# A change to a kernel

A Trainium2 kernel in raw Bass. Each change is traced through the code before it is run; then its result is given, and at the end why.

## The inputs

From the reference program:

~~~python
kernel_name = 'mk_xattn_ffn_d4_seqx_r8_f9d2dc'
~~~

The reference program's inputs, by name, type and shape:

~~~text
x: float32 [16, 128, 256]
ctx_2048: float32 [16, 128, 256]
fside_S2_0: float32 [128]
mask_SxS2_bc0: bool [128, 128]
mask_BxS2_bk0: bool [16, 128]
L0_xattn_Wq: float32 [256, 256]
L0_xattn_bq: float32 [256]
L0_xattn_Wk: float32 [64, 256]
L0_xattn_bk: float32 [64]
L0_xattn_Wv: float32 [64, 256]
L0_xattn_bv: float32 [64]
L0_xattn_Wo: float32 [256, 256]
L0_xattn_bo: float32 [256]
L0_ffn_w_gate: float32 [1024, 256]
L0_ffn_w_up: float32 [1024, 256]
L0_ffn_w_down: float32 [256, 1024]
L1_xattn_k: float32 [16, 256]
L1_ffn_w_norm: float32 [256]
L1_ffn_w_router: float32 [256, 32]
L1_ffn_w_gate: float32 [32, 256, 176]
L1_ffn_w_up: float32 [32, 256, 176]
L1_ffn_w_down: float32 [32, 176, 256]
L1_ffn_sw_gate: float32 [256, 704]
L1_ffn_sw_up: float32 [256, 704]
L1_ffn_sw_down: float32 [704, 256]
L1_ffn_w_shared_gate: float32 [256, 1]
L2_xattn_Wq: float32 [256, 256]
L2_xattn_Wk: float32 [64, 256]
L2_xattn_Wv: float32 [64, 256]
L2_xattn_Wfc: float32 [256, 256]
L2_xattn_bfc: float32 [256]
L2_ffn_Wr: float32 [16, 256]
L2_ffn_bias: float32 [16]
L2_ffn_Wg: float32 [16, 256, 128]
L2_ffn_Wu: float32 [16, 256, 128]
L2_ffn_Wd: float32 [16, 128, 256]
L2_ffn_sWg: float32 [256, 128]
L2_ffn_sWu: float32 [256, 128]
L2_ffn_sWd: float32 [128, 256]
L3_ffn_gate_kernel: float32 [256, 8]
L3_ffn_wi_0: float32 [8, 256, 256]
L3_ffn_wi_1: float32 [8, 256, 256]
L3_ffn_wo: float32 [8, 256, 256]
~~~

## The kernel

This version passes the check below. Parts that the changes do not touch are left out, as marked.

~~~python
import itertools
from contextlib import ExitStack, contextmanager
import numpy as np
import concourse.bass as bass
from concourse import mybir
P = 128
B = 16
T = B * P
D = 256
KC = D // P
H, HD = 32, 8
G = 8
# ... lines 13 to 63 left out
def after(t, n):
    return not isinstance(t, int) or t >= n
def ahead(t, n, total=B):
    return not isinstance(t, int) or t + n < total
EPS_Q = float(np.float32(1e-5))
FF = 1024
NF = FF // P
# ... lines 71 to 78 left out
class Core:
    def __init__(self, nc, ctx, dram):
# ... lines 81 to 108 left out
        self.ffn_raw = [self.sb(f"ffn_raw{n}", [P, KC * FF], F32, self.early) for n in range(3)]
        self.had = self.sb("had_matrix", [P, P], F32, self.early)
        self.w_int = [self.sb(f"w_int{n}", [P, KC * FF], BF16, self.early) for n in range(3)]
        self.w_sum = self.sb("w_sum", [P, 6], F32, self.early)
        self.w_all = self.sb("w_all", [P, P, 6], F32, self.early)
        self.w_mean, self.w_scale = (self.sb(n, [P, 3], F32, self.early) for n in ("w_mean", "w_scale"))
# ... lines 115 to 128 left out
    def sb(self, name, shape, dt=F32, ctx=None):
        return (ctx or self.ctx).enter_context(self.nc.sbuf_tensor(name, shape, dt))
# ... lines 131 to 166 left out
def normalise(dve, core, out, b):
    return dve.tensor_scalar(out, core.xt(b), core.stats[:, bass.ds(b, 1), 0], core.rstd[:, bass.ds(b, 1)],
                             ALU.subtract, ALU.mult)
# ... lines 170 to 173 left out
def load_inputs(core):
    nc, dram = core.nc, core.dram
    with core.stage() as st:
# ... lines 177 to 202 left out
        def _(act):
            act.wait_ge(s["kv_put"], 1)
            act.activation(a["kvT0"][:, :], ps_kv[:, 0:P], ACT.Identity, bias=a["bias_kv"][:, :]).then_inc(s["kv_done"], 1)
# ... lines 206 to 237 left out
def load_ahead(core, sp, b):
    if b < 3:
        for half in range(2):
            sp.dma_start(core.ffn_raw[b][:, half * FF:half * FF + FF],
                         core.dram[("l0f_wg", "l0f_wu", "l0f_wd")[b]][:, half * FF:half * FF + FF]).then_inc(core.ffn_in[b], 16)
# ... lines 243 to 251 left out
def hold_experts(core, name, ctx):
    E, FE = EXPERTS[name]
    FCH = min(FE, P)
    core.experts[name] = (core.sb(f"{name}_w_gu_all", [P, E * KC * 2 * FE], F32, ctx),
                          core.sb(f"{name}_w_d_all", [FCH, E * (FE // FCH) * D], F32, ctx))
def load_experts(core, sp, name):
    w_gu_all, w_d_all = core.experts[name]
    E = EXPERTS[name][0]
# ... lines 260 to 263 left out
def gqa_attention(core, name, w, masked):
    nc, dram = core.nc, core.dram
    with core.stage() as st:
        held_sb, held_sem = (core.first_sb, core.first_sem) if masked else (core.second_sb, core.second_sem)
        def sb(n, shape, dt=F32):
            if n in held_sb:
                return held_sb[n]
            return core.sb(f"{name}_{n}", shape, dt, st)
# ... lines 272 to 284 left out
        xn = sb("xn", [P, D])
# ... lines 286 to 302 left out
        (w_in, const_done, mask_done, xn_done, xnT_put, xnT_done, q_put, q_done, kv_put, kv_done, k_out,
         k_spread, v_put, v_done, s_put, max_done, exp_done, t_put, t_done_v, t_done_a, pv_put, o_done, r_put, attn_done,
         a_put, a_done, y_put, y_read, rstd_done) = (sem(n) for n in (
             "w_in", "const_done", "mask_done", "xn_done", "xnT_put", "xnT_done", "q_put", "q_done",
# ... lines 307 to 330 left out
        def _(sp):
# ... lines 332 to 345 left out
            def turn(b, u):
                keep_k(b, u)
                if ahead(b, 2):
# ... lines 349 to 377 left out
        def _(pool):
# ... lines 379 to 382 left out
            for u in range(2):
                pool.memset(v_aug[u][:, :], 0.0).then_inc(const_done, 1)
            pool.wait_ge(const_done, 2)
            for u in range(2):
                pool.memset(v_places(u)[:, :, :, HD], 1.0).then_inc(const_done, 1)
# ... lines 388 to 399 left out
            def quantise(step):
# ... lines 401 to 405 left out
                if part == 0:
                    pool.tensor_scalar(raw, raw, core.w_scale[:, n:n + 1], MAGIC, ALU.mult, ALU.add)
                elif part == 1:
                    pool.tensor_scalar(raw, raw, MAGIC + 1.0, MAGIC - 1.0, ALU.min, ALU.max)
                else:
                    pool.tensor_scalar(core.w_int[n][:, :], raw, -MAGIC, 1.0, ALU.add, ALU.mult)
# ... lines 412 to 424 left out
        def _(dve):
            def sum_weights(n, half):
                dve.wait_ge(core.ffn_in[n], 16 * (half + 1))
                dve.tensor_reduce(core.w_sum[:, 2 * n + half:2 * n + half + 1], core.ffn_raw[n][:, half * FF:half * FF + FF],
                                  AX.X, ALU.add, apply_absolute_value=True).then_inc(sum_done, 1)
            def mean_weights():
                dve.wait_ge(core.sums_in, 16)
                dve.tensor_reduce(core.w_mean[:, :], core.w_all[:, :, :].rearrange("p q (n h) -> p n q h", h=2), AX.XY, ALU.add)
            def scale_weights():
                dve.drain()
                dve.tensor_scalar(core.w_mean[:, :], core.w_mean[:, :], 1.0 / (D * FF), 1e-5, ALU.mult, ALU.max)
                dve.drain()
                dve.reciprocal(core.w_scale[:, :], core.w_mean[:, :]).then_inc(scale_done, 1)
            def xn_of(b):
# ... lines 439 to 441 left out
                normalise(dve, core, xn[:, :], b).then_inc(xn_done, 1)
# ... lines 443 to 454 left out
            def weigh(b, u):
                dve.wait_ge(r_put, b + 1)
                o = ps_o[:, :].rearrange("p (h e) -> p h e", h=H)
                dve.reciprocal(recip[:, :], o[:, :, HD])
# ... lines 459 to 481 left out
            def batch(b, u):
                if ahead(b, 2):
# ... lines 484 to 549 left out
        def _(act):
            def copy_xnT(b):
# ... lines 552 to 556 left out
                act.activation(xnT[:, :, :].rearrange("p c t -> p (c t)"), ps_io[:, 0:D], ACT.Copy)\
                    .then_inc(xnT_done, 1)
            def copy_kv(b, u):
# ... lines 560 to 563 left out
                if masked:
                    act.activation(kvT[u][:, :], ps_io[:, D:D + P], ACT.Identity, bias=bias_kv[:, :]).then_inc(kv_done, 1)
                else:
                    act.activation(kvT[u][:, :], ps_io[:, D:D + P], ACT.Copy).then_inc(kv_done, 1)
            def copy_q(b, u):
# ... lines 569 to 571 left out
                for c in range(KC):
                    src = ps_io[:, D + c * P:D + c * P + P]
                    if masked:
                        act.activation(qT[u][:, c, :], src, ACT.Identity, bias=bias_q[:, c:c + 1]).then_inc(q_done, 1)
                    else:
                        act.activation(qT[u][:, c, :], src, ACT.Copy).then_inc(q_done, 1)
            def copy_v(b, u):
# ... lines 579 to 581 left out
                act.activation(v_places(u)[:, :, :, 0:HD],
                               ps_io[:, 0:G * HD].rearrange("p (c j d) -> p c j d", c=KC, j=4), ACT.Copy).then_inc(v_done, 1)
            def exps(b, c):
                for j in range(4):
# ... lines 586 to 589 left out
                    for r in range(R):
                        last = act.activation(prob[4 * c + j][:, r * P:r * P + P], ps_s[j][:, r * P:r * P + P], ACT.Exp,
                                              bias=neg_max[:, j, r:r + 1])
                    last.then_inc(exp_done, 1)
            def copy_probT(b, c, j):
# ... lines 595 to 599 left out
                act.activation(probT[4 * c + j][:, :], ps_t[j % 2][:, :], ACT.Copy).then_inc(t_done_a, 1)
            def copy_o(b):
# ... lines 602 to 604 left out
                act.activation(o_sb[:, :], ps_o[:, :], ACT.Copy).then_inc(o_done, 1)
            def batch(b, u):
                exps(b, 0)
                if ahead(b, 1):
# ... lines 609 to 615 left out
                if ahead(b, 2):
# ... lines 617 to 620 left out
            act.wait_ge(const_done, 4)
# ... lines 622 to 631 left out
        def _(pe):
            def turn_xn(b):
# ... lines 634 to 642 left out
                for c in range(KC):
                    last = pe.transpose(ps_io[:, c * P:c * P + P], xn[:, c * P:c * P + P], core.ident[:, :])
# ... lines 645 to 710 left out
            def turn_attn(b, u):
                pe.wait_ge(attn_done, b + 1)
                if ahead(b, 2):
# ... lines 714 to 727 left out
            def batch(b, u):
# ... lines 729 to 738 left out
                if ahead(b, 1):
# ... lines 740 to 753 left out
                if ahead(b, 1):
                    masks(b + 1, 0, 1 - u, 0)
                if ahead(b, 2):
# ... lines 757 to 759 left out
                if ahead(b, 1):
# ... lines 761 to 763 left out
                if ahead(b, 1):
# ... lines 765 to 767 left out
                if ahead(b, 1):
# ... lines 769 to 792 left out
def channel_attention(core, name):
    nc, dram = core.nc, core.dram
    CH, CD = 8, 16
    with core.stage() as st:
        def sb(n, shape, dt=F32):
            return core.sb(f"{name}_{n}", shape, dt, st)
# ... lines 799 to 802 left out
        xn, shift = [sb(f"xn{u}", [P, D]) for u in range(2)], sb("shift", [P, B])
# ... lines 804 to 819 left out
        (const_done, combined, var_done, q_spread, v_done, s_put, max_done, exp_done, t_put, t_done_v, t_done_a, pv_put, o_done,
         r_put, attn_done, a_put, x_done) = (sem(n) for n in (
             "const_done", "combined", "var_done", "q_spread", "v_done", "s_put", "max_done", "exp_done", "t_put",
# ... lines 823 to 843 left out
        def _(pool):
            for u in range(2):
                pool.memset(v_aug[u][:, :, :, :], 0.0).then_inc(const_done, 1)
            pool.wait_ge(const_done, 2)
            for u in range(2):
                pool.memset(v_aug[u][:, :, :, CD], 1.0).then_inc(const_done, 1)
            pool.memset(eps_pair[:, 0:1], 0.0).then_inc(const_done, 1)
            pool.memset(eps_pair[:, 1:2], LN_EPS).then_inc(const_done, 1)
# ... lines 852 to 876 left out
            def spread(b, u):
                if b >= READY:
                    find_rstd(b, b + 1)
                pool.tensor_scalar(xn[u][:, :], core.xt(b), core.rstd[:, b:b + 1], shift[:, b:b + 1], ALU.mult, ALU.add)
# ... lines 881 to 883 left out
                pool.tensor_tensor(q_head[u][:, :, :], xn[u][:, :].unsqueeze(1).broadcast_to([P, 2, D]),
# ... lines 885 to 900 left out
        def _(dve):
# ... lines 902 to 918 left out
            def weigh(b, u, c):
                dve.wait_ge(r_put, b * 2 + c + 1)
                o = ps_o[:, :].rearrange("p (m h e) -> p m h e", m=2, h=4)
                dve.reciprocal(recip[:, :, :], o[:, :, :, CD])
# ... lines 923 to 948 left out
            def batch(b, u):
                look = after(b, READY - 2) and ahead(b, 2)
# ... lines 951 to 962 left out
            dve.wait_ge(const_done, 6)
# ... lines 964 to 976 left out
        def _(act):
            def values(b, u):
# ... lines 979 to 981 left out
                act.activation(v_aug[u][:, :, :, 0:CD], ctxT[u][:, :, :].rearrange("p c (h d) -> p c h d", h=CH),
                               ACT.Copy).then_inc(v_done, 1)
            def exps(b, c, j):
# ... lines 985 to 988 left out
                for m in range(2):
                    last = act.activation(prob[4 * c + j][:, m * D:m * D + D], ps_s[j][:, m * D:m * D + D], ACT.Exp,
                                          bias=neg_max[:, j, m:m + 1])
                last.then_inc(exp_done, 1)
            def copy_probT(b, c, j):
# ... lines 994 to 996 left out
                act.activation(probT[4 * c + j][:, :], ps_t[j % 2][:, :], ACT.Copy).then_inc(t_done_a, 1)
            def copy_o(b, c):
# ... lines 999 to 1001 left out
                act.activation(o_sb[c][:, :], ps_o[:, :], ACT.Copy).then_inc(o_done, 1)
            def batch(b, u):
                for c in range(2):
# ... lines 1005 to 1015 left out
                    if c == 1 and ahead(b, 1):
                        values(b + 1, 1 - u)
            act.wait_ge(const_done, 6)
# ... lines 1019 to 1033 left out
                        if m == 0 and (c or after(b, 1)):
                            pe.wait_ge(exp_done, b * CH + 4 * c + j - 3)
                        mm = pe.matmul(ps_s[j][:, m * D:m * D + D], q_head[u][rows, c, m * P:m * P + P], ctx[u][rows, :],
                                       start=True, stop=True)
                        if m:
                            mm.then_inc(s_put, 1)
            def turn_prob(b, c, j):
                n = b * CH + 4 * c + j
                pe.wait_ge(exp_done, n + 1)
                if c or j >= 2 or after(b, 1):
                    pe.wait_ge((t_done_a, t_done_v)[j % 2], b * 4 + 2 * c + j // 2)
                for m in range(2):
                    for k in range(2):
                        last = pe.transpose(ps_t[j % 2][:, k * D + m * P:k * D + m * P + P],
                                            prob[4 * c + j][:, m * D + k * P:m * D + k * P + P], core.ident[:, :])
                last.then_inc(t_put, 1)
            def weigh_values(b, c, u):
                pe.wait_ge(t_done_a, b * 4 + 2 * c + 2)
                pe.wait_ge(t_done_v, b * 4 + 2 * c + 2)
                if c == 0:
                    pe.wait_ge(v_done, b + 1)
                if c or after(b, 1):
                    pe.wait_ge(attn_done, b * 2 + c)
                for k in range(2):
                    for j in range(4):
                        last = pe.matmul(ps_o[32 * j:32 * j + 32, :], v_aug[u][:, k, 2 * j + c, :],
                                         probT[4 * c + j][:, k * D:k * D + D], start=(k == 0), stop=(k == 1))
                last.then_inc(pv_put, 1)
            def turn_o(b, c):
                pe.wait_ge(o_done, b * 2 + c + 1)
                for m in range(2):
                    last = pe.transpose(ps_o[:, m * P:m * P + P], o_sb[c][:, m * P:m * P + P], core.ident[:, :])
                last.then_inc(r_put, 1)
            def turn_attn(b, u):
                pe.wait_ge(attn_done, b * 2 + 2)
                if after(b, 1):
                    pe.wait_ge(x_done, b)
                for m in range(2):
                    last = pe.transpose(ps_out[:, m * P:m * P + P], attn[u][:, m, :], core.ident[:, :])
                last.then_inc(a_put, 1)
            def batch(b, u):
                scores(b, 0, u)
                if after(b, 2):
                    turn_o(b - 2, 1)
                if after(b, 1):
                    turn_prob(b - 1, 1, 0)
                    turn_prob(b - 1, 1, 1)
                    weigh_values(b - 1, 0, 1 - u)
                    turn_prob(b - 1, 1, 2)
                    turn_prob(b - 1, 1, 3)
                if after(b, 2):
                    turn_attn(b - 2, u)
                scores(b, 1, u)
                if after(b, 1):
                    turn_o(b - 1, 0)
                turn_prob(b, 0, 0)
                turn_prob(b, 0, 1)
                if after(b, 1):
                    weigh_values(b - 1, 1, 1 - u)
                turn_prob(b, 0, 2)
                turn_prob(b, 0, 3)
            over_tiles(pe, batch)
            turn_o(B - 2, 1)
            for j in range(4):
                turn_prob(B - 1, 1, j)
            weigh_values(B - 1, 0, 1)
            turn_attn(B - 2, 0)
            turn_o(B - 1, 0)
            weigh_values(B - 1, 1, 1)
            turn_o(B - 1, 1)
            turn_attn(B - 1, 1)
MAGIC = 1.5 * 2.0 ** 23
def hadamard_ffn(core, name):
    nc, dram = core.nc, core.dram
    with core.stage() as st:
        def sb(n, shape, dt=F32):
            return core.sb(f"{name}_{n}", shape, dt, st)
        def sem(n):
            return core.sem(f"{name}_{n}", st)
        wq, w_mean = core.w_int, core.w_mean
# ... lines 1114 to 1120 stand in the diff
        xq = sb("xq", [P, D], BF16)
        xqT = [sb(f"xqT{u}", [P, KC, P], BF16) for u in range(2)]
        a_max, a_rec = [sb(f"a_max{u}", [P, 1]) for u in range(2)], sb("a_rec", [P, 1])
        deq = [sb(f"deq{u}", [P, 2]) for u in range(2)]
        b_max, b_rec = sb("b_max", [P, 1]), sb("b_rec", [P, 1])
        b_deq = [sb(f"b_deq{u}", [P, 1]) for u in range(2)]
        gate = sb("gate", [P, FF])
        prod = [sb(f"prod{u}", [P, FF]) for u in range(2)]
# ... lines 1129 to 1135 stand in the diff
        ps_u = core.ps(f"{name}_ps_u", [P, FF], F32, st)
        ps_t = core.ps(f"{name}_ps_t", [P, W4], F32, st)
        ps_q = core.ps(f"{name}_ps_q", [P, W4], F32, st)
        ps_f = core.ps(f"{name}_ps_f", [P, FF], F32, st)
        ps_hqT = ps_q[:, 0:D].bitcast(BF16)
        ps_xqT = ps_q[:, 0:P].bitcast(BF16)
        ps_y = ps_q[:, D:2 * D]
        (const_done, xq_done, deq_done, xqT_put, xqT_done, gate_put,
         up_put, silu_done, prod_done, mixed_done, mixT_put, mixT_done, had_put, b_scale, round_done, hq_done,
         hqT_put, hqT_done, y_put, x_done) = (sem(n) for n in (
             "const_done", "xq_done", "deq_done", "xqT_put",
             "xqT_done", "gate_put", "up_put", "silu_done", "prod_done", "mixed_done", "mixT_put", "mixT_done",
             "had_put", "b_scale", "round_done", "hq_done", "hqT_put", "hqT_done", "y_put", "x_done"))
        rstd_done, shift_done, normed, x_scaled, x_rounded = (sem(n) for n in (
            "rstd_done", "shift_done", "normed", "x_scaled", "x_rounded"))
        zeroed = sem("zeroed")
        block = st.enter_context(nc.Block())
        @block.sync
        def _(sp):
            sp.wait_ge(zeroed, 1)
            sp.dma_start(core.results[:, :].rearrange("(n p) d -> p n d", p=P),
                         core.zeros[:, :].unsqueeze(1).broadcast_to([P, 4 * B + 1, D])).then_inc(core.cleared, 16)
        @block.gpsimd
# ... lines 1159 to 1165 stand in the diff
                    pool.wait_ge(mixT_put, t - 1)
                for n, (src, dst) in enumerate(((prod[u], fly), (fly, prod[u]), (prod[u], mixed[u]))):
                    v, o = (m[:, :].rearrange("p (a two c) -> p a two c", two=2, c=P << n) for m in (src, dst))
                    if n:
                        pool.drain()
                    pool.tensor_tensor(o[:, :, 0, :], v[:, :, 0, :], v[:, :, 1, :], ALU.add)
                    last = pool.tensor_tensor(o[:, :, 1, :], v[:, :, 0, :], v[:, :, 1, :], ALU.subtract)
                last.then_inc(mixed_done, 1)
            over_tiles(pool, butterflies)
        @block.vector
        def _(dve):
            def shifts(lo, hi):
                dve.scalar_tensor_tensor(out=shift[:, lo:hi], in0=core.stats[:, lo:hi, 0], scalar=-1.0, in1=core.rstd[:, lo:hi],
                                         op0=ALU.mult, op1=ALU.mult).then_inc(shift_done, 1)
            def measure_x(t, u):
                dve.wait_ge(normed, t + 1)
                dve.tensor_reduce(a_max[u][:, :], xn[u][:, :], AX.X, ALU.max, apply_absolute_value=True)
                dve.drain()
# ... lines 1184 to 1196 stand in the diff
                if after(t, 2):
                    dve.wait_ge(mixed_done, t - 1)
                dve.scalar_tensor_tensor(out=prod[u][:, :], in0=ps_u[:, :], scalar=deq[u][:, 1:2], in1=gate[:, :],
                                         op0=ALU.mult, op1=ALU.mult).then_inc(prod_done, 1)
            def scale_h(t, u):
                dve.wait_ge(had_put, t + 1)
                dve.tensor_reduce(b_max[:, :], ps_f[:, :], AX.X, ALU.max, apply_absolute_value=True)
                dve.drain()
                dve.tensor_scalar(b_max[:, :], b_max[:, :], 32 * EPS_Q, 1.0 / 128, ALU.max, ALU.mult)
                dve.drain()
                dve.tensor_scalar(b_deq[u][:, :], b_max[:, :], w_mean[:, 2:3], 1.0 / 32, ALU.mult, ALU.mult)
                dve.reciprocal(b_rec[:, :], b_max[:, :]).then_inc(b_scale, 1)
            def quantise_h(t):
# ... lines 1210 to 1216 stand in the diff
                                         op0=ALU.mult, op1=ALU.add).then_inc(x_done, 1)
# ... lines 1218 to 1225 stand in the diff
                if ahead(t, 4):
                    measure_x(t + 4, u)
                if after(t, 1):
                    add_to_x(t - 1, 1 - u)
                quantise_h(t)
# ... lines 1231 to 1244 stand in the diff
            finish_rows(dve, core, 0, B - 1)
            add_to_x(B - 1, 1)
            finish_rows(dve, core, B - 1, B)
        @block.scalar
        def _(act):
            def norm(t, u):
                act.activation(xn[u][:, :], core.xt(t), ACT.Identity, bias=shift[:, bass.ds(t, 1)],
# ... lines 1252 to 1269 stand in the diff
            def copy_mixedT(t, half):
                act.wait_ge(mixT_put, 2 * t + half + 1)
                if after(t, 1) and half == 0:
                    act.wait_ge(had_put, t)
# ... lines 1274 to 1282 stand in the diff
                if after(t, 1) and half == 0:
                    act.wait_ge(y_put, t)
                act.activation(hqT[:, half * W4:half * W4 + W4], ps_hqT, ACT.Copy).then_inc(hqT_done, 1)
            def tile(t, u):
                copy_mixedT(t, 0)
                copy_mixedT(t, 1)
                if ahead(t, 2):
                    silu(t + 2, u)
                if after(t, 1):
                    copy_hqT(t - 1, 0)
                    copy_hqT(t - 1, 1)
                if ahead(t, 3):
                    copy_xqT(t + 3, 1 - u)
                round_h(t)
                if ahead(t, 4):
# ... lines 1298 to 1320 stand in the diff
        @block.tensor
        def _(pe):
            def turn_xq(t, u):
                pe.wait_ge(xq_done, t + 1)
                if after(t, 1):
                    pe.wait_ge(xqT_done, t)
                if after(t, 4):
                    pe.wait_ge(hqT_done, 2 * t - 6)
                for c in range(KC):
                    last = pe.transpose(ps_xqT[:, c * P:c * P + P], xq[:, c * P:c * P + P], core.identb[:, :])
                last.then_inc(xqT_put, 1)
            def gate_up(t, u, which):
                if which == 0:
                    pe.wait_ge(xqT_done, t + 1)
                for ps, w, free, put in ((ps_g, gate_w, silu_done, gate_put), (ps_u, up_w, prod_done, up_put))[which:which + 1]:
                    if after(t, 1):
                        pe.wait_ge(free, t)
                    for h in range(2):
                        for c in range(KC):
                            last = pe.matmul(ps[:, h * W4:h * W4 + W4], xqT[u][:, c, :], w[:, c, h * W4:h * W4 + W4],
                                             start=(c == 0), stop=(c == KC - 1))
                    last.then_inc(put, 1)
            def turn_mixed(t, u, half):
                if half == 0:
                    pe.wait_ge(mixed_done, t + 1)
                if half or after(t, 1):
                    pe.wait_ge(mixT_done, 2 * t + half)
                for c in range(half * NF // 2, (half + 1) * NF // 2):
                    at = (c % (NF // 2)) * P
                    last = pe.transpose(ps_t[:, at:at + P], mixed[u][:, c * P:c * P + P], core.ident[:, :])
                last.then_inc(mixT_put, 1)
            def transform(t, half):
# ... lines 1353 to 1359 stand in the diff
                    last.then_inc(had_put, 1)
            def turn_hq(t, half):
                if half == 0:
                    pe.wait_ge(hq_done, t + 1)
                    if after(t, 1):
                        pe.wait_ge(x_done, t)
                    if ahead(t, 3):
                        pe.wait_ge(xqT_done, t + 4)
                else:
                    pe.wait_ge(hqT_done, 2 * t + 1)
                for c in range(NF // 2):
                    at = half * W4 + c * P
                    last = pe.transpose(ps_hqT[:, c * P:c * P + P], hq[:, at:at + P], core.identb[:, :])
                last.then_inc(hqT_put, 1)
            def down(t):
                pe.wait_ge(hqT_done, 2 * t + 2)
                if ahead(t, 4):
                    pe.wait_ge(xqT_done, t + 5)
                for c in range(NF):
                    last = pe.matmul(ps_y, hqT[:, c * P:c * P + P], down_w[:, c, :], start=(c == 0), stop=(c == NF - 1))
                last.then_inc(y_put, 1)
            def tile(t, u):
                for half in range(2):
                    turn_mixed(t, u, half)
                    if ahead(t, 2):
                        gate_up(t + 2, u, half)
                for half in range(2):
                    transform(t, half)
                    if after(t, 1):
                        turn_hq(t - 1, half)
                if ahead(t, 3):
                    turn_xq(t + 3, 1 - u)
                if after(t, 1):
                    down(t - 1)
            pe.wait_ge(core.had_in, 16)
            turn_xq(0, 0)
            turn_xq(1, 1)
            gate_up(0, 0, 0)
            gate_up(0, 0, 1)
            turn_xq(2, 0)
            gate_up(1, 1, 0)
            gate_up(1, 1, 1)
            over_long_pipe(pe, tile)
            turn_hq(B - 1, 0)
            turn_hq(B - 1, 1)
            down(B - 1)
def gated_long_conv(core, name):
    nc, dram = core.nc, core.dram
    NH, N8 = 16, 8
    COLS = B * N8 * N8
    with core.stage() as st:
        def sb(n, shape, dt=F32, c=st):
            return core.sb(f"{name}_{n}", shape, dt, c)
        def sem(n):
            return core.sem(f"{name}_{n}", st)
        ctxT, taps = core.ctxT, core.taps
        vT = sb("vT", [P, KC, B, P])
        outT = sb("outT", [P, KC, B, P])
        (xn_done, xnT_put, xnT_done, kv_done, tap_done, y_put, z_done, fold_done, gated, sum_put, skipped,
         out_put, x_done) = (sem(n) for n in (
             "xn_done", "xnT_put", "xnT_done", "kv_done", "tap_done", "y_put", "z_done", "fold_done",
             "gated", "sum_put", "skipped", "out_put", "x_done"))
        ctx_in = [sem(f"ctx_in{r}") for r in range(RING)]
        rstd_done, shift_done, weighed = (sem(n) for n in ("rstd_done", "shift_done", "weighed"))
        with ExitStack() as ph:
            xn = [sb(f"xn{u}", [P, D], F32, ph) for u in range(2)]
            ctx = [sb(f"ctx{r}", [P, D], F32, ph) for r in range(RING)]
            part = [sb(f"part{u}", [P, D], F32, ph) for u in range(2)]
            skip_row = [sb(f"skip_row{u}", [P, D], F32, ph) for u in range(2)]
            shift = sb("shift", [P, B], F32, ph)
            ps = [core.ps(f"{name}_ps_x{u}", [P, W4], F32, ph) for u in range(2)]
            ps_sum = [core.ps(f"{name}_ps_sum{u}", [P, W4], F32, ph) for u in range(2)]
            block = ph.enter_context(nc.Block())
            @block.sync
            def _(sp):
                def load(b, r):
                    if after(b, RING):
                        sp.wait_ge(weighed, b - (RING - 1))
                    sp.dma_start(ctx[r][:, :], dram["ctx"][bass.ds(b, 1)].rearrange("a p d -> p (a d)"))\
                      .then_inc(ctx_in[r], 16)
# ... lines 1440 to 1448 left out
            def _(dve):
# ... lines 1450 to 1455 left out
                def gate(b, r):
# ... lines 1457 to 1461 left out
                    dve.scalar_tensor_tensor(out=part[u][:, :], in0=xn[u][:, :], scalar=core.skip[:, :],
# ... lines 1463 to 1470 left out
                def tile(b, r):
                    if ahead(b, 1):
# ... lines 1473 to 1479 left out
            def _(act):
                def norm(b):
# ... lines 1482 to 1485 left out
                    act.activation(xn[u][:, :], core.xt(b), ACT.Identity, bias=shift[:, b:b + 1],
                                   scale=core.rstd[:, b:b + 1]).then_inc(xn_done, 1)
                def copy_xnT(b):
                    act.wait_ge(xnT_put, b + 1)
                    act.activation(vT[:, :, b, :], ps[b % 2][:, 0:D].rearrange("p (c t) -> p c t", c=KC), ACT.Copy)\
# ... lines 1491 to 1501 left out
            def _(pe):
                def turn(b, u):
# ... lines 1504 to 1506 left out
                    for c in range(KC):
                        last = pe.transpose(ps[u][:, c * P:c * P + P], xn[u][:, c * P:c * P + P], core.ident[:, :])
# ... lines 1509 to 1519 left out
        with ExitStack() as ph:
# ... lines 1521 to 1538 left out
            def _(act):
                act.wait_ge(core.conv_in, 16 * (KC + 3))
                def stage(h, u):
                    if after(h, 2):
                        act.wait_ge(y_put, h * 2 - 2)
                    act.activation(tap[u][:, :], taps[:, bass.ds(h, 1), :].rearrange("p a l -> p (a l)"), ACT.Copy)\
# ... lines 1545 to 1601 left out
def moe_ffn(core, name, E, K, FE, capacity=None, shared=0, rms=False, biased=False, renorm=False, top_softmax=False,
# ... lines 1603 to 1613 left out
    with core.stage() as st:
        def sb(n, shape, dt=F32):
            return core.sb(f"{name}_{n}", shape, dt, st)
# ... lines 1617 to 1630 left out
        before, onesb = sb("before", [P, P], BF16), sb("onesb", [P, P], BF16)
# ... lines 1632 to 1667 left out
        if biased:
            bias = sb("bias", [P, E])
        if rms:
            norm_w = sb("norm_w", [P, D])
            xn, rms_f = [sb(f"xn{u}", [P, D]) for u in range(RING)], sb("rms_f", [P, B])
# ... lines 1673 to 1686 left out
        (w_in, sw_in, const_done, row_done, xT_put, xT_done,
         l_put, l_done, max_done, e_done, chosen_done, place_put, counted, owner_done, tile_marked, row_scaled, pair_marked, time_marked, row_marked, tokens_put, tokens_done, from_done, to_done, gate_e,
         sg_put, s_silu, s_early_mul, s_mul, sd_put, sd_done, in_turned, in_copied, gu_put, e_silu, e_mul, h_turned,
         h_copied, yd_put, y_copied, added) = (sem(n) for n in (
             "w_in", "sw_in", "const_done", "row_done",
# ... lines 1692 to 1733 left out
        def _(sp):
            sp.dma_start(router[:, :, :], dram[f"{name}_router"]).then_inc(w_in, 16)
            if biased:
                sp.dma_start(bias[:, :], dram[f"{name}_bias"].partition_broadcast(P)).then_inc(w_in, 16)
# ... lines 1738 to 1797 left out
        def _(pool):
# ... lines 1799 to 1813 left out
            pool.iota(expert[:, :], [[1, E]], base=0, channel_multiplier=0, allow_small_or_imprecise_dtypes=True)\
                .then_inc(const_done, 1)
            pool.memset(before[:, :], 1.0).then_inc(const_done, 1)
            pool.memset(onesb[:, :], 1.0).then_inc(const_done, 1)
            pool.wait_ge(const_done, 3)
            pool.affine_select(out=before[:, :], in_=before[:, :], compare_op=ALU.is_gt, fill=0.0, base=0,
                               pattern=[[1, P]], channel_multiplier=-1).then_inc(const_done, 1)
            for out, pattern, rowwise in ((tile_no, [[1, NT]], 0), (lane, [[1, P]], 0), (row_of, [[0, 1]], 1)):
                pool.iota(out[:, :], pattern, base=0, channel_multiplier=rowwise,
                          allow_small_or_imprecise_dtypes=True).then_inc(const_done, 1)
            if not capacity:
                pool.memset(ones_e[:, :], 1.0).then_inc(const_done, 1)
# ... lines 1826 to 1871 left out
        def _(dve):
# ... lines 1873 to 1880 left out
            def row(t):
                if rms:
                    dve.wait_ge(normed, t + 1)
                    dve.scalar_tensor_tensor(out=row_of_tile(t), in0=xn[t % RING][:, :], scalar=rms_f[:, t:t + 1],
# ... lines 1885 to 1887 left out
            def keep_logits(t):
                dve.wait_ge(l_put, t + 1)
                if biased:
                    dve.tensor_tensor(logit[:, t, :], ps_r[t % 2][:, 0:NL], bias[:, :], ALU.add).then_inc(l_done, 1)
# ... lines 1892 to 1918 left out
            dve.wait_ge(const_done, n_const)
# ... lines 1920 to 1932 left out
            if not top_softmax:
                dve.tensor_tensor(prob[:, :, :], logit[:, :, 0:E], best.broadcast_to([P, B, E]), ALU.subtract)
            dve.tensor_tensor(weight[:, :, :], top[:, :, 0:K], best.broadcast_to([P, B, K]), ALU.subtract)\
# ... lines 1936 to 1939 left out
            else:
# ... lines 1941 to 1943 left out
                dve.tensor_scalar(tiles[:, :], tiles[:, :], 1.0 / 256 - 0.5, MAGIC, ALU.add, ALU.add)
                dve.drain()
                dve.tensor_scalar(tiles[:, :], tiles[:, :], MAGIC, None, ALU.subtract)
# ... lines 1947 to 1949 left out
                dve.tensor_tensor(base[:, :], ends[:, :], tiles[:, :], ALU.subtract)
# ... lines 1951 to 1974 left out
            dve.tensor_scalar(slot_tile[:, :, :], slot_tile[:, :, :], MAGIC, MAGIC, ALU.add, ALU.subtract)
# ... lines 1976 to 2023 left out
            dve.reciprocal(red[:, :], red[:, :])
# ... lines 2025 to 2031 left out
            if renorm:
# ... lines 2033 to 2037 left out
                dve.reciprocal(red[:, :], red[:, :])
                dve.drain()
                dve.tensor_tensor(weight[:, :, :], weight[:, :, :], red[:, :].unsqueeze(2).broadcast_to([P, B, K]), ALU.mult)
            if rms:
# ... lines 2042 to 2044 left out
                dve.reciprocal(gate_f[:, :], gate_f[:, :])
# ... lines 2046 to 2069 left out
            def expert_tile(j, r):
                if ahead(j, 1, NT):
# ... lines 2072 to 2129 left out
        def _(act):
            def norm(t):
                if t >= RING:
                    act.wait_ge(row_done, t - (RING - 1))
                act.activation(xn[t % RING][:, :], core.xt(t), ACT.Identity, bias=shift[:, t:t + 1],
                               scale=core.rstd[:, t:t + 1]).then_inc(normed, 1)
            def copy_xT(t):
# ... lines 2137 to 2139 left out
                act.activation(xT[:, :, x_cols(t)], ps_x[t % 2][:, :].rearrange("p (c t) -> p c t", c=KC),
                               ACT.Copy).then_inc(xT_done, 1)
            def early_step(n):
# ... lines 2143 to 2147 left out
                act.activation(s_up[n % 2][0:m, :], ps_u[n % 2][0:m, :], ACT.Copy).then_inc(s_silu, 1)
            def rescale(t):
                act.activation(core.xt(t), core.xt(t), ACT.Identity, bias=shift[:, t:t + 1],
                               scale=grow[:, t:t + 1]).then_inc(rescaled, 1)
# ... lines 2152 to 2167 left out
            if rms:
                act.activation(gate_f[:, :], logit[:, :, E], ACT.Exp, scale=-1.0).then_inc(gate_e, 1)
# ... lines 2170 to 2180 left out
            with nc.allow_low_precision(reason="whole numbers under 256"):
                if push:
                    for k in range(K):
                        last = act.activation(in_tile[:, 2, k::K, :], marks[:, k::K, :], ACT.Copy, scale=float(k + 1))
                    last.then_inc(pair_marked, 1)
                for t in range(B):
                    act.activation(in_tile[:, 1, t * K:t * K + K, :], marks[:, t * K:t * K + K, :], ACT.Copy,
                                   scale=float(t)).then_inc(time_marked, 1)
# ... lines 2189 to 2192 left out
            def copy_in(j, u):
# ... lines 2194 to 2196 left out
                act.activation(xinT[u][:, :, :].rearrange("p c t -> p (c t)"), ps_x[u][:, :], ACT.Copy)\
# ... lines 2198 to 2203 left out
            def copy_h(j, u):
# ... lines 2205 to 2207 left out
                act.activation(hT_sb[u][:, :, :].rearrange("p c t -> p (c t)"), ps_u[u][0:FCH, 0:NJ * P], ACT.Copy)\
                    .then_inc(h_copied, 1)
            def expert_tile(j, r):
                if ahead(j, 2, NT):
                    copy_in(j + 2, r % 2)
                if ahead(j, 1, NT):
# ... lines 2214 to 2228 left out
        def _(pe):
# ... lines 2230 to 2286 left out
            pe.wait_ge(const_done, n_const)
# ... lines 2288 to 2360 left out
            def expert_tile(j, r):
                if ahead(j, 2, NT):
                    turn_in(j + 2, (r + 2) % XR)
                if ahead(j, 1, NT):
# ... lines 2365 to 2403 left out
    core.second_sb = {n: core.sb(f"l2a_{n}", shape, F32, ctx) for n, shape in (
        ("wq", [P, KC, D]), ("wkv", [P, KC, P]), ("ctxT0", [P, KC, P]))}
    core.second_sem = {n: ctx.enter_context(core.nc.semaphore(f"l2a_{n}")) for n in ("w_in", "ctx_in0")}
# ... lines 2407 to 2413 left out
    core.carried = {"got": core.sb("l2f_got", [P, RING * K * D], F32, ctx),
                    "weight": core.sb("l2f_weight", [P, B, K], F32, ctx),
                    "from_slot": core.sb("l2f_from_slot", [P, B, K], U32, ctx)}
def build(nc, dram, out, stages):
    with ExitStack() as ctx:
        core = Core(nc, ctx, dram)
        core.out = out
# ... lines 2421 to 2499 left out
~~~

## The check

Each version is built for the chip and then run in the instruction-level simulator with its race detector on. The run must end, and the outputs must be finite and agree with the reference within bounds. A version can fail by a data race, a semaphore race, a deadlock, NaN or inf, wrong values, a read of memory that it has not written, or a refusal by the build. The simulator fills memory that was never written with NaN and refuses most reads of bytes that still belong to an earlier tile. The race detector takes semaphore waits and drains, with what follows from them, as order. Queue order serves between TensorE's matmuls and transposes, except in the row-tile case below; on another engine it does not order a compute instruction's write after an earlier compute instruction's read, whatever the distance. It also counts as data races, when nothing orders them, two engines on one PSUM bank and 32-partition quadrant, reads included; two matmuls from different row tiles of one tiling mode into one bank and quadrant; and two Pool instructions in which different Q7 cores both read or both write the same 16 partitions, the cores being counted from each operand's start partition. A wait on an engine's compute instruction covers its earlier compute instructions. Most reads of SBUF or PSUM bytes last written under another tensor's name are refused, padding included.

## Change 1, to the kernel above

~~~diff
--- before.py
+++ after.py
@@ -1114,7 +1114,7 @@
         gate_w, up_w = (wq[n][:, :].rearrange("p (c f) -> p c f", c=KC) for n in range(2))
         down_w = wq[2][:, :].rearrange("p (c f) -> p c f", c=NF)
         had = core.had
-        magic = sb("magic", [P, 1])
+        magic, clip_at, top_level = (sb(n, [P, 1]) for n in ("magic", "clip_at", "top_level"))
         xn = [sb(f"xn{u}", [P, D]) for u in range(2)]
         xr = sb("xr", [P, D])
         shift = sb("shift", [P, B])
@@ -1129,7 +1129,6 @@
         fly = sb("fly", [P, FF])
         mixed = [sb(f"mixed{u}", [P, FF]) for u in range(2)]
         mixedT = sb("mixedT", [P, FF])
-        rounded = sb("rounded", [P, FF])
         hq = sb("hq", [P, FF], BF16)
         hqT = sb("hqT", [P, FF], BF16)
         ps_g = core.ps(f"{name}_ps_g", [P, FF], F32, st)
@@ -1159,7 +1158,8 @@
         def _(pool):
             rstd_in_parts(pool, core, rstd_done)
             pool.memset(core.zeros[:, :], 0.0).then_inc(zeroed, 1)
-            pool.memset(magic[:, :], MAGIC).then_inc(const_done, 1)
+            for n, value in ((magic, MAGIC), (clip_at, MAGIC + 127.0), (top_level, 127.0)):
+                pool.memset(n[:, :], value).then_inc(const_done, 1)
             def butterflies(t, u):
                 pool.wait_ge(prod_done, t + 1)
                 if after(t, 2):
@@ -1184,13 +1184,9 @@
                 dve.tensor_scalar(a_max[u][:, :], a_max[u][:, :], 1e-5, 1.0 / 128, ALU.max, ALU.mult)
                 dve.drain()
                 dve.reciprocal(a_rec[:, :], a_max[u][:, :]).then_inc(x_scaled, 1)
-                dve.tensor_scalar(deq[u][:, :], w_mean[:, 0:2], a_max[u][:, :], None, ALU.mult)\
-                   .then_inc(deq_done, 1)
-            def clip_x(t):
-                dve.wait_ge(x_rounded, t + 1)
-                if after(t, 1):
-                    dve.wait_ge(xqT_put, t)
-                dve.tensor_scalar(xq[:, :], xr[:, :], MAGIC, 127.0, ALU.subtract, ALU.min).then_inc(xq_done, 1)
+                for n in range(2):
+                    dve.tensor_scalar(deq[u][:, n:n + 1], w_mean[:, n:n + 1], a_max[u][:, :], None, ALU.mult)\
+                       .then_inc(deq_done, 1)
             def gate_times_up(t, u):
                 dve.wait_ge(silu_done, t + 1)
                 dve.wait_ge(up_put, t + 1)
@@ -1210,7 +1206,7 @@
                 dve.wait_ge(round_done, t + 1)
                 if after(t, 1):
                     dve.wait_ge(hqT_put, 2 * t)
-                dve.tensor_scalar(hq[:, :], rounded[:, :], MAGIC, 127.0, ALU.subtract, ALU.min).then_inc(hq_done, 1)
+                dve.tensor_scalar(hq[:, :], ps_f[:, :], MAGIC, 127.0, ALU.subtract, ALU.min).then_inc(hq_done, 1)
             def add_to_x(t, u):
                 dve.wait_ge(y_put, t + 1)
                 dve.scalar_tensor_tensor(out=core.xt(t), in0=ps_y, scalar=b_deq[u][:, :], in1=core.xt(t),
@@ -1218,8 +1214,6 @@
                 dve.drain()
                 row_stats(dve, core, t)
             def tile(t, u):
-                if ahead(t, 3):
-                    clip_x(t + 3)
                 if ahead(t, 2):
                     gate_times_up(t + 2, u)
                 scale_h(t, u)
@@ -1231,14 +1225,11 @@
             dve.wait_ge(rstd_done, 1)
             shifts(0, FIRST)
             measure_x(0, 0)
-            clip_x(0)
             dve.wait_ge(rstd_done, 2)
             shifts(FIRST, B)
             measure_x(1, 1)
-            clip_x(1)
             gate_times_up(0, 0)
             measure_x(2, 0)
-            clip_x(2)
             gate_times_up(1, 1)
             measure_x(3, 1)
             over_x_pipe(dve, tile)
@@ -1252,18 +1243,22 @@
                                scale=core.rstd[:, bass.ds(t, 1)]).then_inc(normed, 1)
             def round_x(t, u):
                 act.wait_ge(x_scaled, t + 1)
-                if after(t, 1):
-                    act.wait_ge(xq_done, t)
                 act.activation(xr[:, :], xn[u][:, :], ACT.Identity, bias=magic[:, :], scale=a_rec[:, :])\
                     .then_inc(x_rounded, 1)
+            def clip_x(t):
+                act.wait_ge(x_rounded, t + 1)
+                if after(t, 1):
+                    act.wait_ge(xqT_put, t)
+                act.activation(xq[:, :], xr[:, :], ACT.Relu, bias=clip_at[:, :], scale=-1.0).then_inc(xq_done, 1)
             def copy_xqT(t, u):
                 act.wait_ge(xqT_put, t + 1)
                 if after(t, 2):
                     act.wait_ge(up_put, t - 1)
-                act.activation(xqT[u][:, :, :].rearrange("p c t -> p (c t)"), ps_xqT, ACT.Copy).then_inc(xqT_done, 1)
+                act.activation(xqT[u][:, :, :].rearrange("p c t -> p (c t)"), ps_xqT, ACT.Identity, bias=top_level[:, :],
+                               scale=-1.0).then_inc(xqT_done, 1)
             def silu(t, u):
                 act.wait_ge(gate_put, t + 1)
-                act.wait_ge(deq_done, t + 1)
+                act.wait_ge(deq_done, 2 * t + 2)
                 if after(t, 1):
                     act.wait_ge(prod_done, t)
                 act.activation(gate[:, :], ps_g[:, :], ACT.Silu, scale=deq[u][:, 0:1]).then_inc(silu_done, 1)
@@ -1274,9 +1269,7 @@
                 act.activation(mixedT[:, half * W4:half * W4 + W4], ps_t[:, :], ACT.Copy).then_inc(mixT_done, 1)
             def round_h(t):
                 act.wait_ge(b_scale, t + 1)
-                if after(t, 1):
-                    act.wait_ge(hq_done, t)
-                act.activation(rounded[:, :], ps_f[:, :], ACT.Identity, bias=magic[:, :], scale=b_rec[:, :])\
+                act.activation(ps_f[:, :], ps_f[:, :], ACT.Identity, bias=magic[:, :], scale=b_rec[:, :])\
                     .then_inc(round_done, 1)
             def copy_hqT(t, half):
                 act.wait_ge(hqT_put, 2 * t + half + 1)
@@ -1298,23 +1291,29 @@
                     round_x(t + 4, u)
                 if ahead(t, 5):
                     norm(t + 5, 1 - u)
+                if ahead(t, 4):
+                    clip_x(t + 4)
             act.wait_ge(shift_done, 1)
             norm(0, 0)
             norm(1, 1)
-            act.wait_ge(const_done, 1)
+            act.wait_ge(const_done, 3)
             round_x(0, 0)
+            clip_x(0)
             round_x(1, 1)
             copy_xqT(0, 0)
+            clip_x(1)
             norm(2, 0)
             copy_xqT(1, 1)
             silu(0, 0)
             round_x(2, 0)
+            clip_x(2)
             act.wait_ge(shift_done, 2)
             norm(3, 1)
             copy_xqT(2, 0)
             silu(1, 1)
             round_x(3, 1)
             norm(4, 0)
+            clip_x(3)
             over_x_pipe(act, tile)
             copy_hqT(B - 1, 0)
             copy_hqT(B - 1, 1)
@@ -1353,7 +1352,7 @@
                 if half == 0:
                     pe.wait_ge(mixT_done, 2 * t + 2)
                     if after(t, 1):
-                        pe.wait_ge(round_done, t)
+                        pe.wait_ge(hq_done, t)
                 for c in range(half * NF // 2, (half + 1) * NF // 2):
                     last = pe.matmul(ps_f[:, c * P:c * P + P], mixedT[:, c * P:c * P + P], had[:, :], start=True, stop=True)
                 if half:
~~~

### Trace

1. The hunks in diff order:
- SBUF: `magic` becomes three [P, 1] tiles, adding `clip_at` and `top_level`.
- `rounded` [P, FF] F32 is removed, 4 KiB per partition.
- Pool: three memsets, so `const_done` reaches 3.
- DVE `measure_x`: the one `deq` write becomes two, so `deq_done` rises by 2 per tile. The DVE `clip_x` is deleted with its `x_rounded` and `xqT_put` waits.
- DVE `quantise_h` reads `ps_f` instead of `rounded`.
- DVE `tile` and prologue lose their `clip_x` calls.
- Act `round_x` loses `wait_ge(xq_done, t)`. A new Act `clip_x` writes `xq` with Relu.
- `copy_xqT` undoes the reflection, and `silu` waits for `deq_done` 2t+2.
- Act `round_h` writes `ps_f` in place and loses its `hq_done` wait.
- Act `tile` and prologue gain `clip_x` calls and wait for `const_done` 3.
- PE `transform` waits for `hq_done` t instead of `round_done` t.

2. Constants and arithmetic. MAGIC is 12582912, where the fp32 spacing is 1, so MAGIC + 127 is exact. `xr` holds MAGIC + k with k in about -128..128. `Relu(-xr + clip_at)` gives max(127 - k, 0), that is 0..255, and every such whole number is exact in bf16. The copy computes 127 - v, so it returns min(k, 127), as the old clip did. The Trainium skill's ScalarE page gives scale and bias as one fused step with a single rounding, so nothing is lost. `act.wait_ge(const_done, 3)` precedes the first use of all three columns. The values are right.

3. `deq`. For t=0 the counts are 1 and 2, and `silu(0)` waits for 2. For t=7 it waits for 16, and for t=15 it waits for 32, which is the total. All increments come from DVE in order. Does `gate_times_up` read `deq[u][:, 1:2]` on DVE too early? It waits for `silu_done` t+1, and that silu waited for both writes. The rewrite in `measure_x(t + 4, u)` follows `silu_done` t+3 and several drains, which closes it.

4. In-place `ps_f`. `round_h(t)` waits for `b_scale` t+1, which comes after DVE's reduce over `ps_f` and after drains. DVE then reads at `round_done` t+1. PE overwrites only after `wait_ge(hq_done, t)`, which is attached to that read. At t=1 the wait is 1, met by `quantise_h(0)` in DVE's tile 0. At t=15 it is 15, met in tile 14. No two engines share a `ps_f` bank at once. The tile is fp32, so the Act write to PSUM is legal. `b_rec` is rewritten by `scale_h(t+1)` only after `had_put` t+2, whose transform waited for `hq_done` t+1, so that is closed too.

5. Progress. Act prologue: `round_x(0)` needs `x_scaled` 1 and `clip_x(0)` needs `x_rounded` 1. `round_x(1)` needs `x_scaled` 2 from `measure_x(1)`, which needs `normed` 2, given earlier. `copy_xqT(0)` needs `turn_xq(0)`, which needs `xq_done` 1. `clip_x(1)` needs `xqT_put` 1. `silu(0)` needs `gate_put` 1, which follows `turn_xq(1)` with `xq_done` 2. `round_x(2)` needs `x_scaled` 3, after `gate_times_up(0)`. `clip_x(3)` needs `xqT_put` 3, already waited for by `copy_xqT(2)`. In tile 0, `copy_xqT(3)` needs `turn_xq(3)` with `xq_done` 4, which the prologue gives. `clip_x(4)` needs `xqT_put` 4, seen in the same tile. In tile 1, `turn_xq(4)` needs `xq_done` 5 and `hqT_done` 2, and Act copies `hqT` before `copy_xqT(4)`. No cycle appears.

6. The deleted DVE `clip_x` carried `wait_ge(x_rounded, t + 1)`. Did anything rest on it? `a_rec` is one buffer: `measure_x` writes it through `dve.reciprocal(a_rec[:, :], ...)`, and Act's `round_x` reads it as `scale=a_rec[:, :]`. Prologue on DVE now: `measure_x(0, 0)`, wait `rstd_done` 2, `shifts(FIRST, B)`, `measure_x(1, 1)`. The last waits for `normed` 2, incremented by `norm(1, 1)`, which stands on Act before `round_x(0, 0)`. So `normed` 2 says nothing about `round_x(0)`'s read of `a_rec`. `rstd_done` 2 comes from Pool's `rstd_in_parts`, whose body is not printed. The printed call passes only `rstd_done`, and no printed Pool line ahead of it waits on `round_x`. Formerly `clip_x(0)` held DVE until `x_rounded` 1. Now tile 1's reciprocal can overwrite `a_rec` while or before `round_x(0)` reads it: a cross-engine write after read with no order.

7. The same hazard later. `measure_x(2)` follows `gate_times_up(0)`, which waits for `silu_done` 1, and `silu(0)` stands after `round_x(1)` on Act. `measure_x(3)` follows `silu_done` 2, after `round_x(2)`. In tile t=5, `measure_x(9)` follows `silu_done` 8, and `silu(7)` in Act's tile 5 stands after `round_x(8)` of tile 4. The last, `measure_x(15)` in tile 11, follows `silu_done` 14, after `round_x(14)`. Only tile 1 in the prologue is open.

8. `xr` on Act. `clip_x(0)` reads `xr`, and `round_x(1, 1)` writes `xr` next. Is there a wait between them? The only one is `act.wait_ge(x_scaled, t + 1)` = 2, and DVE reaches it without any `xq_done` or later event. ScalarE queue order does not order a write after a read under the check, so this is a second open pair. It was formerly closed by `wait_ge(xq_done, 1)`.

9. The rest of `xr`. `clip_x(1)` to `round_x(2)`: `copy_xqT(1, 1)` waits for `xqT_put` 2, which needs `xq_done` 2, closed. `clip_x(2)` to `round_x(3)`: `copy_xqT(2)` waits for `xqT_put` 3, closed. `clip_x(3)` to `round_x(4)`: `copy_xqT(3)` in tile 0, closed. In the loop, `clip_x(t + 4)` and `round_x(t + 5)` have `copy_xqT(t + 4)` between them, closed up to t=10. The read after write inside `clip_x` is closed by `x_rounded`. The `xq` overwrite is closed by `wait_ge(xqT_put, t)`.

10. Weighing. Arithmetic, `deq_done` counts, the `ps_f` reuse and progress all hold. Two accesses in the prologue have lost their order: Act's own read and rewrite of `xr` across `clip_x(0)` and `round_x(1)`, and DVE's rewrite of `a_rec` in `measure_x(1)` against `round_x(0)`. The `xr` pair lacks order on every schedule, and the `a_rec` pair lacks any printed edge. Wrong values could follow from `a_rec` only in an unlucky timing, and the detector reports the unordered pairs first. The forecast is a data race at the start of the FFN.

Verdict before the run: it fails with a data race (chance of passing: 4 in 100).

### Result

The version failed with a data race.

~~~text
RaceCondition: Single-core race (core 0)
WRITE(l0f_a_rec) without proper synchronization with prior op READ(l0f_a_rec) which is Activation instruction #611, but this WRITE is only synchronized with Activation instructions through #610.
Prior Instruction I-3258 : ACT Activation wait:S[l0f_x_scaled]>=1 out=[dt.float32@l0f_xr_set:[[256, 128], [1, 256]]] in=[dt.float32@l0f_xn0_set:[[256, 128], [1, 256]], dt.float32@l0f_magic_set:[[1, 128], [1, 1]], dt.float32@l0f_a_rec_set:[[1, 128], [1, 1]], 0] func=ActivationFunctionType.Identity  update:S[l0f_x_rounded]++1
Current Instruction I-2934 : DVE Reciprocal out=[dt.float32@l0f_a_rec_set:[[1, 128], [1, 1]]] in=[dt.float32@l0f_a_max1_set:[[1, 128], [1, 1]]]  update:S[l0f_x_scaled]++1
~~~

## Trying a fix

Step 6 found it: I-3258 is `round_x(0)` reading `a_rec`, Activation #611; I-2934 is `measure_x(1, 1)`'s reciprocal, covered only through #610. DVE must wait for `x_rounded` t before rewriting. Step 8's `xr` pair needs the deleted `xq_done` wait back in `round_x`.

~~~diff
--- before.py
+++ after.py
@@ -1184,4 +1184,6 @@
                 dve.tensor_scalar(a_max[u][:, :], a_max[u][:, :], 1e-5, 1.0 / 128, ALU.max, ALU.mult)
                 dve.drain()
+                if after(t, 1):
+                    dve.wait_ge(x_rounded, t)
                 dve.reciprocal(a_rec[:, :], a_max[u][:, :]).then_inc(x_scaled, 1)
                 for n in range(2):
@@ -1244,4 +1246,6 @@
             def round_x(t, u):
                 act.wait_ge(x_scaled, t + 1)
+                if after(t, 1):
+                    act.wait_ge(xq_done, t)
                 act.activation(xr[:, :], xn[u][:, :], ACT.Identity, bias=magic[:, :], scale=a_rec[:, :])\
                     .then_inc(x_rounded, 1)
~~~

Each overwrite now waits for the completion of the last read. `round_x(t - 1)` needs only `x_scaled` t and `clip_x(t - 2)`, and `clip_x(t - 1)` stands before `round_x(t)` on Act, so neither wait closes a cycle. Counts and space are unchanged. Later tiles already had the `a_rec` order, so the loop gains little risk. What remains is a second fault that the first hid, perhaps around the in-place `ps_f`; a pass is likely. Chance of passing: 88 in 100.

The patched version passed the check.

The run confirms the two waits together, in the simulator and not on a chip. The first answers the message; the `xq_done` hunk was not tested alone. The patch cures the fault and gives up the overlap of tile 1's reciprocal with `round_x(0)`. A second `a_rec` buffer could also serve there. "needs only `x_scaled` t and `clip_x(t - 2)`" is false, since it leaves out what stands earlier in Act's queue: `act.wait_ge(const_done, 3)` before `round_x(0)`, and `silu(0)` with its wait on `gate_put` before `round_x(2)`.

## Why change 1 failed

The check's rule decides: a cross-engine write after a read needs order from a wait, direct or through others. Before the change, DVE's own `clip_x(0)` supplied it. A chip can be harmed too: the Trainium skill's architecture page calls unsynchronised access by independent engines a real hazard, and `round_x(0)` also waits for `const_done` 3, which Pool raises after its `core.zeros` memset, so tile 1's reciprocal could land first (not run).

The trace in hindsight. Step 6 decided it, and step 7 holds in limiting the `a_rec` fault to tile 1. Step 6 leaned on the unprinted body of `rstd_in_parts`; the message settles that doubt. Its sentence that the printed call passes only `rstd_done` is false: the call passes `pool` and `core` too. Step 8's `xr` pair was named by no message and stays unshown by the runs. The patched version does not have it: `act.wait_ge(xq_done, t)` is back in `round_x`.

To carry over. When a block with a wait moves to another engine, list each buffer that the old engine reads or rewrites afterwards, and check in the prologue as well as the loop that some remaining wait, direct or through others, covers the other engine's accesses that must come first.
